# A change to a kernel

A Trainium2 kernel in raw Bass. Each change is traced through the code before it is run; then its result is given, and at the end why.

## The inputs

From the reference program:

~~~python
kernel_name = 'mk_seq_preln_d1_jaxref_r2_f092b4'
_drawn_inputs = setup_inputs
def setup_inputs(seed: int=0):
    np.random.seed(seed)
    _w = jnp.asarray
    def _L0_attn_setup():
        import jax, jax.numpy as jnp
        import numpy as np
        import math
        B, L, D, N = (8, 2048, 512, 16)
        key = jax.random.key(seed)
        k1, k2, k3, k4, k5, k6 = jax.random.split(key, 6)
        return {'x': jax.random.normal(k1, (B, L, D), dtype=jnp.float32), 'delta': jax.random.normal(k2, (D, N, 1), dtype=jnp.float32), 'alpha': jax.random.normal(k3, (D, N, 1), dtype=jnp.float32), 'beta': jax.random.normal(k4, (D, N, 1), dtype=jnp.float32), 'gamma': jax.random.normal(k5, (D, N), dtype=jnp.float32), 'omega': jax.random.normal(k6, (D,), dtype=jnp.float32)}
    _L0_attn_in = _L0_attn_setup()
    def _L0_ffn_setup():
        import jax, jax.numpy as jnp
        import numpy as np
        SL, BS, HS = (1024, 4, 512)
        FF = 2048
        E, RANK, TOPK = (8, 64, 2)
        key = jax.random.key(seed)
        ks = jax.random.split(key, 7)
        s = 0.02
        return {'x': jax.random.normal(ks[0], (SL, BS, HS), jnp.float32), 'expert_weights': jax.random.uniform(ks[1], (SL * BS, TOPK), jnp.float32), 'expert_indices': jax.random.randint(ks[2], (SL * BS, TOPK), 0, E).astype(jnp.int32), 'w1_A': jax.random.normal(ks[3], (E * RANK, HS), jnp.float32) * s, 'w1_B': jax.random.normal(ks[4], (E * RANK, FF), jnp.float32) * s, 'w2_A': jax.random.normal(ks[5], (E * RANK, FF), jnp.float32) * s, 'w2_B': jax.random.normal(ks[6], (E * RANK, HS), jnp.float32) * s}
    _L0_ffn_in = _L0_ffn_setup()
    _d = {'L0_attn_x': _L0_attn_in['x'], 'L0_attn_delta': _L0_attn_in['delta'], 'L0_attn_alpha': _L0_attn_in['alpha'], 'L0_attn_beta': _L0_attn_in['beta'], 'L0_attn_gamma': _L0_attn_in['gamma'], 'L0_attn_omega': _L0_attn_in['omega'], 'L0_ffn_expert_weights': _L0_ffn_in['expert_weights'], 'L0_ffn_expert_indices': _L0_ffn_in['expert_indices'], 'L0_ffn_w1_A': _L0_ffn_in['w1_A'], 'L0_ffn_w1_B': _L0_ffn_in['w1_B'], 'L0_ffn_w2_A': _L0_ffn_in['w2_A'], 'L0_ffn_w2_B': _L0_ffn_in['w2_B']}
    _x0 = _d['L0_attn_x']
    _d['L0_attn_x'] = jax.random.normal(jax.random.fold_in(jax.random.key(seed), 1), (8, 4096, 512), dtype=_x0.dtype)
    del _x0
    return _d
def setup_inputs(seed=0):
    import zlib
    import numpy as np
    out = dict(_drawn_inputs(seed))
    spreads = {}
    factors = {'L0_ffn_expert_weights': 8.0,
     'L0_ffn_w1_A': 8.0,
     'L0_ffn_w1_B': 8.0,
     'L0_ffn_w2_A': 8.0,
     'L0_ffn_w2_B': 8.0}
    for name, (base, spread) in spreads.items():
        noise = np.random.default_rng([zlib.crc32(name.encode()), seed]).standard_normal(out[name].shape)
        drawn = base * np.exp(spread * noise) if base else spread * noise
        out[name] = jnp.asarray(drawn.astype(out[name].dtype))
    for name, factor in factors.items():
        out[name] = (out[name] * factor).astype(out[name].dtype)
    return out
~~~

## The kernel

This version passes the check below. Parts that the changes do not touch are left out, as marked.

~~~python
from contextlib import ExitStack
import concourse.bass as bass
from concourse import mybir
F32 = mybir.dt.float32
I32 = mybir.dt.int32
ALU = mybir.AluOpType
ACT = mybir.ActivationFunctionType
AX_X = mybir.AxisListType.X
P = 128
FAR = 1e36
TINY = 1e-30
EPS = 1e-5
def wait(eng, sem, value):
    if isinstance(value, int) and value <= 0:
        return
    eng.wait_ge(sem, value)
def now(eng, *values):
    for v in values:
        if not isinstance(v, int):
            eng.compute_val(v)
def hold(eng, sem, value, met):
    now(eng, value)
    eng.wait_ge(met, 1)
    wait(eng, sem, value)
def build(nc, x, delta, alpha, beta, gamma, omega, ew, ei, w1a, w1b, w2a, w2b, out, ei_experts=8):
    B, L, D = x.shape
    N = gamma.shape[1]
    CH = L // P
    HB = P // CH
    NH = B // HB
    DG = D // P
    R = B * CH
    UC = P // N
    NU = D // UC
# ... lines 35 to 40 stand in the diff
    NI = P + N
    QB = UC // 2
    CR = 2 * P
    LR = 4
    LBUF = 4
    NL = P // LR
    LR2 = 2
# ... lines 48 to 54 stand in the diff
    RANK = w1a.shape[0] // E
    T = ei.shape[0]
    TK = ei.shape[1]
    FF = w1b.shape[1]
    ER = E * RANK
    KC = D // P
    FC = FF // P
    TT = T // P
    RT = (T * TK + E * (P - 1)) // P
    RT += RT % 2
    NOWHERE = 1 << 20
    assert T == L and PIECES % 4 == 0
    assert TK * TT == 2 * NK
    assert RT // 2 - 4 >= NL2 // 2 and TT * 4 == P and T <= HB * L
    assert T <= L and ER == D and RANK == 64 and TK == 2 and TT % 2 == 0 and FC % 4 == 0
    x_rows = x.rearrange("b (c s) d -> s (b c) d", s=P)
    o_rows = out.rearrange("b (c t) d -> (b c) t d", t=P)
    ctx = ExitStack()
    with ctx:
        def sb(name, shape, dt=F32):
# ... lines 75 to 87 stand in the diff
        far = sb("far", [P, CR + P])
        half = sb("half", [P, 2])
        carry = sb("carry", [P, 2, (UC + 1) * P])
        chunk_s = sb("chunk_s", [P, 2, P])
        shift_s = sb("shift_s", [P, 2, HB, CH])
        state = sb("state", [P, 2, P])
        mean = sb("mean", [P, R])
        var = sb("var", [P, R])
        rstd = sb("rstd", [P, R])
        rate = sb("rate", [P, NU])
        coef = sb("coef", [P, NU])
        ident = sb("ident", [P, P])
# ... lines 100 to 115 stand in the diff
        load1a = xb_all[:, 0:KC * D].rearrange("p (m d) -> p m d", m=KC)
        o = KC * D
        load2a = xb_all[:, o:o + KC * FF].rearrange("p (m f) -> p m f", m=KC)
        o += KC * FF
        w1at = xb_all[:, o:o + KC * ER].rearrange("p (k r) -> p k r", k=KC)
        assert o + KC * ER <= P * P
        w2bs = xb_all[:, 0:KC * D].rearrange("p (k d) -> p k d", k=KC)
        o = KC * D
        res_x, res_n, res_t, res_a, res_o = (
            xb_all[:, o + 2 * D * j:o + 2 * D * (j + 1)].rearrange("p (k d) -> p k d", k=2) for j in range(5))
# ... lines 126 to 131 left out
        ring2 = xb_all[:, o:o + 2 * LR2 * D].rearrange("p (k r d) -> p k r d", k=2, r=LR2)
        o += 2 * LR2 * D
        stats2 = xb_all[:, o:o + 6 * P].rearrange("p (r f) -> p r f", f=6)
        assert o + 6 * P <= 2 * P * P
        tok_x, tok_n = (xn_row[:, 2 * D * j:2 * D * (j + 1)].rearrange("p (k d) -> p k d", k=2) for j in range(2))
        tok_t, tok_a = (raw_row[:, 2 * D * j:2 * D * (j + 1)].rearrange("p (k d) -> p k d", k=2) for j in range(2))
        act_h = [raw_row.rearrange("p (f r) -> p f r", f=FC), cen_row.rearrange("p (f r) -> p f r", f=FC)]
        tok_x = xn_row[:, 0:2 * D].rearrange("p (k d) -> p k d", k=2)
        zeros_f = carry[:].rearrange("p k c -> p (k c)")[:, 0:D]
        slots_f = carry[:].rearrange("p k c -> p (k c)")[0:RT, D:D + P]
# ... lines 142 to 145 left out
        hot = carry_row[:, 0:3 * E * TT].rearrange("p (k e j) -> p k e j", k=3, e=E)
        o = 3 * E * TT
        rank_in = carry_row[:, o:o + E * TT].rearrange("p (e j) -> p e j", e=E)
        o += E * TT
# ... lines 150 to 152 left out
        o += E * TT
# ... lines 154 to 156 left out
        t_of = xn_row[0:1, D:D + RT * E].rearrange("p (t e) -> p t e", e=E)
        t_le = xn_row[0:1, D + RT * E:D + 2 * RT * E].rearrange("p (t e) -> p t e", e=E)
# ... lines 159 to 161 left out
        route_w = sb("route_w", [P, E, TT])
        small = sb("small", [P, 8, E])
        smalli = sb("smalli", [P, E], I32)
# ... lines 165 to 170 left out
        t_ef = sb("t_ef", [1, RT])
        t_e = sb("t_e", [1, RT], I32)
        slots_i = sb("slots_i", [RT, P], I32)
        slots = sb("slots", [P, RT], I32)
# ... lines 175 to 179 left out
        ps = ctx.enter_context(nc.psum_tensor("ps", [P, 8, 512], F32))
        s_par = sem("s_par")
        s_om = sem("s_om")
        s_const = sem("s_const")
        s_prep = sem("s_prep")
        s_tap = sem("s_tap")
        s_exp = sem("s_exp")
# ... lines 187 to 192 stand in the diff
        s_load2 = [sem(f"s_load2{k}") for k in range(2)]
        s_free2 = sem("s_free2")
        s_dv = sem("s_dv")
        s_std = sem("s_std")
        s_x = sem("s_x")
        s_w = sem("s_w")
        s_cen = sem("s_cen")
        s_raw = sem("s_raw")
        s_xn = sem("s_xn")
        s_loc = sem("s_loc")
# ... lines 203 to 245 left out
        s_rr = [sem(f"s_rr{k}") for k in range(2)]
        s_rx = [sem(f"s_rx{k}") for k in range(2)]
        s_rw = sem("s_rw")
        s_r1 = sem("s_r1")
        s_r2 = sem("s_r2")
# ... lines 251 to 257 stand in the diff
        block = ctx.enter_context(nc.Block())
        def tile_half(i):
            return (i // BT) % 2
        xb_row = xb[:].rearrange("p h a b -> p (h a) b")
        def unit_view(eng, i, k):
            row = tile_half(i) * P
            col = (i % BT) * KD + k * UC
            if not isinstance(i, int):
                row, col = eng.snap(row), eng.snap(col)
            return xb_row[:, bass.ds(row, P), bass.ds(col, UC)]
        def in_pairs(eng, n, step, later=None, lag=2):
            def pair(q):
                for k in range(2):
                    j = q * 2 + k
                    step(j, k)
                    if later is not None and not (isinstance(j, int) and j < lag):
# ... lines 274 to 279 left out
                for j in range(n - lag, n):
                    later(j, j % 2)
        def over_blocks(eng, g, step):
            step(g * NK, True, False)
            with eng.Fori(g * NK + 1, (g + 1) * NK - 1) as i:
# ... lines 285 to 291 stand in the diff
            def const(ins):
                nonlocal n
# ... lines 294 to 299 stand in the diff
            const(pool.memset(own[:], 1.0))
            const(pool.affine_select(out=own[:], in_=own[:], compare_op=ALU.is_ge, fill=0.0,
                                     base=0, pattern=[[-N, UC]], channel_multiplier=1))
            const(pool.affine_select(out=own[:], in_=own[:], compare_op=ALU.is_ge, fill=0.0,
# ... lines 304 to 311 stand in the diff
            const(pool.tensor_tensor(half[:], own[:, 0:2], own[:, 2:4], ALU.add))
            const(pool.tensor_tensor(half[:], half[:], own[:, 4:6], ALU.add))
            const(pool.tensor_tensor(half[:], half[:], own[:, 6:8], ALU.add))
            const(pool.tensor_scalar(half[:], half[:], -FAR, FAR, ALU.mult, ALU.add))
            cv = far[:, 0:CR].rearrange("p (j t) -> p j t", j=2)
            const(pool.iota(cv, pattern=[[0, 2], [1, P]], base=1, channel_multiplier=0,
                            allow_small_or_imprecise_dtypes=True))
            for j in range(2):
                const(pool.tensor_scalar(cv[:, j, :], cv[:, j, :], half[:, j:j + 1], None, ALU.max))
            const(pool.memset(far[:, CR:], float(P)))
            const(pool.memset(far[:, CR:].rearrange("p (b c) -> p b c", b=HB)[:, :, 0:1], FAR))
            const(pool.memset(shift_s[:], 0.0))
            const(pool.iota(e_of, pattern=[[1, E], [0, TT]], base=0, channel_multiplier=0,
                            allow_small_or_imprecise_dtypes=True))
            const(pool.iota(tok8[:], pattern=[[E, TT]], base=0, channel_multiplier=E * TT,
                            allow_small_or_imprecise_dtypes=True))
            const(pool.memset(ones, 1.0))
            const(pool.memset(tri, 1.0))
            const(pool.affine_select(out=tri, in_=tri, compare_op=ALU.is_gt, fill=0.0,
                                     base=0, pattern=[[1, P]], channel_multiplier=-1))
            const(pool.iota(t_of, pattern=[[1, RT], [0, E]], base=0, channel_multiplier=0,
                            allow_small_or_imprecise_dtypes=True))
            const(pool.memset(slots_i[:], NOWHERE))
            const(pool.memset(pick_g[:], NOWHERE))
            const(pool.memset(pick_s[:], NOWHERE))
            const(pool.memset(stage_p[:], NOWHERE))
            const(pool.memset(stage_r[:], NOWHERE))
            const(pool.memset(t_e[:], 0))
            def keep(q):
                for k in range(LBUF):
                    at = q * (LBUF * LR) + k * LR
                    if not isinstance(at, int):
                        at = pool.snap(at)
                    if isinstance(q, int):
                        pool.wait_ge(s_load[k], 16 * (q + 1))
                    else:
                        hold(pool, s_load[k], 16 * (q + 1), s_const)
                    pool.tensor_copy(xb_row[:, bass.ds(at, LR), :], loadbuf[:, k, :, 0:P]).then_inc(s_keep, 1)
            keep(0)
            with pool.Fori(1, NL // LBUF) as q:
# ... lines 352 to 357 left out
            def send(i, k):
                col = 2 * i + k
                if not isinstance(i, int):
                    col = pool.snap(col)
                wait(pool, s_scat[k], 16 * i)
                pool.tensor_copy(stage_p[:, k:k + 1], pos_col[:, bass.ds(col, 1)]).then_inc(s_stg, 1)
                pool.tensor_copy(stage_r[:, k:k + 1], row_col[:, bass.ds(col, 1)]).then_inc(s_stg, 1)
                hold(pool, s_stg, 2 * (2 * i + k + 1), s_const)
                pool.indirect_dma_start(
                    out=slot_d.rearrange("a b -> (a b)")[:, None],
# ... lines 368 to 373 stand in the diff
                        u = 2 * i + k
                        wait(pool, s_x, tiles_in(i, g))
                        wait(pool, s_xn, u - 1)
# ... lines 377 to 382 stand in the diff
            centres(0)
            for k in range(2):
                pool.wait_ge(s_td[k], 16 * (TT // 2))
            pool.wait_ge(s_sf, 3)
            pool.wait_ge(s_zero, 16 * TT)
            pool.wait_ge(s_zf, 2)
            def gather(t, k):
                tt = t if isinstance(t, int) else pool.snap(t)
                wait(pool, s_g[k], 16 * (t // 2))
                wait(pool, s_gt, t - 1)
                pool.tensor_copy(pick_g[:, k:k + 1], slots[:, bass.ds(tt, 1)]).then_inc(s_pg, 1)
                hold(pool, s_pg, t + 1, s_const)
                pool.indirect_dma_start(
                    out=route_a[:, k, :], out_offset=None, in_=a_d.rearrange("t (e r) -> (t e) r", e=E),
                    in_offset=bass.IndirectOffsetOnAxis(ap=pick_g[:, k:k + 1], axis=0),
                    bounds_check=T * E - 1, oob_is_err=False).then_inc(s_g[k], 16)
            def scatter(t, k):
                tt = t if isinstance(t, int) else pool.snap(t)
                wait(pool, s_s[k], 16 * (t // 2))
                pool.tensor_copy(pick_s[:, k:k + 1], slots[:, bass.ds(tt, 1)]).then_inc(s_pk, 1)
                hold(pool, s_pk, t + 1, s_const)
                wait(pool, s_y, t + 1)
                pool.indirect_dma_start(
                    out=r_d.rearrange("t (e r) -> (t e) r", e=E),
                    out_offset=bass.IndirectOffsetOnAxis(ap=pick_s[:, k:k + 1], axis=0),
                    in_=route_y[:, k, :], in_offset=None,
                    bounds_check=T * E - 1, oob_is_err=False).then_inc(s_s[k], 16)
# ... lines 410 to 418 left out
            with pool.Fori(3, RT // 2) as q:
# ... lines 420 to 423 left out
            scatter(RT - 3, 1)
            scatter(RT - 2, 0)
            scatter(RT - 1, 1)
# ... lines 427 to 429 left out
        def _(sp):
            def piece(g, t, j, per=PR):
                v = (t % 2) * P + j * per, g * P + j * per, (t % DG) * P
                return [a if isinstance(a, int) else sp.snap(a) for a in v]
            def load_tile(g, t, pieces, after=None, value=0, per=PR):
                for j in pieces:
                    r0, row, d0 = piece(g, t, j, per)
                    if after is not None:
                        wait(sp, after, value + 16 * (j + 1))
                    sp.dma_start(xb_row[:, bass.ds(r0, per), :], x_rows[:, bass.ds(row, per), bass.ds(d0, P)])\
                      .then_inc(s_x, 16)
            def store_tile(g, t, pieces):
                for j in pieces:
                    r0, _, d0 = piece(g, t, j)
                    sp.dma_start(o_rows[g * P:(g + 1) * P, j * PR:(j + 1) * PR, bass.ds(d0, P)],
                                 xb_row[:, bass.ds(r0, PR), :]).then_inc(s_out, 16)
            def store_rows(g, t, a, z, pieces, done):
                n, r0, d0 = P // pieces, (t % 2) * P, (t % DG) * P
                return [lambda j=j: sp.dma_start(
                    o_rows[g * P + a:g * P + z, j * n:(j + 1) * n, d0:d0 + P],
                    xb_row[a:z, r0 + j * n:r0 + (j + 1) * n, :]).then_inc(done, 16) for j in range(pieces)]
# ... lines 451 to 461 stand in the diff
                    read = (q - 1) * LBUF + k + 1
                    now(sp, read)
                    wait(sp, s_free, read)
                    wait(sp, s_keep, read)
                    sp.dma_start(loadbuf[:, k], x_rows[:, bass.ds(at, LR), :])\
# ... lines 467 to 495 stand in the diff
                for b in range(BT):
                    if not (first and g == 1 and b < 2):
                        load_weights(t * BT + b)
                    if b == 1 and not first:
                        wait(sp, s_ev, 2 * UT * t)
                    for j in range(2 * PIECES * (b - 1) // (BT - 1), 2 * PIECES * b // (BT - 1)):
                        if first and 0 <= j < PIECES:
                            load_tile(g, t + 1, [j])
                        elif not first and 0 <= j < PIECES:
                            store_tile(g, t - 1, [j])
                        elif PIECES <= j < 2 * PIECES and not first and not final:
                            load_tile(g, t + 1, [j - PIECES], s_out, 16 * PIECES * (t - 1))
                    if final and g == 0 and 4 <= b < 4 + len(weights):
                        if b == 4:
                            sp.wait_ge(s_out, 16 * PIECES * t)
                        for dst, src in weights[2 * (b - 4):2 * (b - 3)]:
                            sp.dma_start(dst, src).then_inc(s_wl, 16)
# ... lines 513 to 522 left out
            others = store_rows(0, DG - 1, CH, P, PIECES, s_out)
            sp.wait_ge(s_first, 32)
            for k in range(2):
                sp.wait_ge(s_scat[k], 16 * NK)
# ... lines 527 to 550 left out
            sp.wait_ge(s_out, 16 * PIECES * DG)
            def up_load(t, k):
                tt = t if isinstance(t, int) else sp.snap(t)
                e = sp.value_load(t_e[0:1, bass.ds(tt, 1)], min_val=0, max_val=E - 1)
                row = sp.snap(e * RANK)
                wait(sp, s_up, 4 * (t - 1))
                sp.dma_start(w1bs[:, k, :], w1b[bass.ds(row, RANK), :]).then_inc(s_wu[k], 16)
# ... lines 558 to 573 left out
            sp.wait_ge(s_dn, RT)
            tiles(1)
            for k in range(2):
                sp.wait_ge(s_s[k], 16 * (RT // 2))
            sp.wait_ge(s_out, 16 * PIECES * (NT - 1))
# ... lines 579 to 585 left out
            def res_store(j, k):
# ... lines 587 to 589 left out
                if not (isinstance(j, int) and j >= TT - 2):
                    sp.dma_start(res_x[:, k, :], one(x_tok, j + 2)).then_inc(s_rx[k], 16)
                if isinstance(j, int) and j == 0:
                    sp.wait_ge(s_ev, 2 * UT * NT)
                n = P // TT
                at = j * n if isinstance(j, int) else sp.snap(j * n)
                row = P + at if isinstance(j, int) else sp.snap(P + j * n)
                sp.dma_start(o_rows[P:2 * P, bass.ds(at, n), (DG - 1) * P:],
                             xb_row[:, bass.ds(row, n), :]).then_inc(s_out, 16)
# ... lines 599 to 601 left out
            sp.wait_ge(s_out, 16 * PIECES * (NT - 1) + 16 * TT)
        @block.scalar
        def _(act):
            act.wait_ge(s_par, 64)
            act.activation(par[:, 4, :], par[:, 0, :], ACT.Sigmoid).then_inc(s_prep, 1)
            act.activation(par[:, 5, :], par[:, 1, :], ACT.Sigmoid).then_inc(s_prep, 1)
            act.wait_ge(s_prep, 4)
            act.activation(par[:, 7, :], par[:, 6, :], ACT.Ln).then_inc(s_prep, 1)
            act.wait_ge(s_prep, 11)
            def table(i, h):
                ii = i if isinstance(i, int) else act.snap(i)
                wait(act, s_tap, i - 1)
# ... lines 614 to 635 stand in the diff
                                         .rearrange("p (d n) -> p d n", d=UC)[:, :, ::-1], ACT.Copy)
                ins.then_inc(s_cp, 1)
            act.wait_ge(s_const, NCONST)
            in_pairs(act, NK, table, table_out, lag=1)
            def deviations(g):
# ... lines 641 to 647 stand in the diff
                view = unit_view(act, i, k)
                for h in range(2):
                    wait(act, s_pe, QB * u + 2 * h + 2)
                    act.activation(view[:, :, 4 * h:4 * h + 4].rearrange("p t (b d) -> p b d t", d=2),
                                   ps[:, QB * k + 2 * h:QB * k + 2 * h + 2, 0:2 * NI]
                                   .rearrange("p b (d t) -> p b d t", t=NI)[:, :, :, 0:P],
                                   ACT.Copy).then_inc(s_ev, 1)
            def steps(i, first, final):
                for k in range(2):
                    u = 2 * i + k
                    col = 2 * (i % NK) + k
                    if not isinstance(i, int):
                        col = act.snap(col)
                    wait(act, s_pe, QB * (u - 1))
                    act.activation(carry[:, k, 0:CR + P], far[:], ACT.Exp, scale=rate[:, bass.ds(col, 1)])\
# ... lines 663 to 667 left out
                    act.activation(shift_s[:, k, :, 1:CH],
                                   ps[:, QB * k, 2 * NI:2 * NI + P]
                                   .rearrange("p (b c) -> p b c", b=HB)[:, :, 0:CH - 1],
                                   ACT.Copy, scale=coef[:, bass.ds(col, 1)]).then_inc(s_sh, 1)
            act.wait_ge(s_rt, NROUTE)
            over_blocks(act, 0, steps)
            evacuate(NK - 1, 1)
            def weights_out(c0, c1):
                for c in range(c0, c1):
                    dst = w1at[:, c, :] if c < KC else w2at[:, c - KC, 0:ER]
                    act.wait_ge(s_wt, c + 1)
                    act.activation(dst, ps[:, c % 2, :], ACT.Copy).then_inc(s_wc, 1)
# ... lines 680 to 683 left out
            def turned(j, k):
                wait(act, s_tt, j + 1)
                act.activation(tok_t[:, k, :], ps[:, k, :], ACT.Copy).then_inc(s_tc, 1)
            in_pairs(act, TT, deviation, turned, lag=1)
            def gelus(t, k):
                for b in range(4):
# ... lines 690 to 693 left out
                    act.activation(act_h[k][:, b * n4:(b + 1) * n4, :].rearrange("p f r -> p (f r)"),
                                   ps[:, b, :], ACT.Gelu).then_inc(s_ge, 1)
            act.wait_ge(s_out, 16 * PIECES * DG)
            weights_out(KC, KC + FC)
            def load2(n, k):
# ... lines 699 to 702 left out
                act.dma_start(ring2[:, k], x_rows[:, bass.ds(at, LR2), :]).then_inc(s_load2[k], 16)
# ... lines 704 to 719 left out
            def results(j, k):
                wait(act, s_r1, j + 1)
                act.activation(res_t[:, k, :], ps[:, 6 + k, :], ACT.Copy).then_inc(s_r2, 1)
            in_pairs(act, TT, results)
        @block.vector
        def _(dve):
            stats1 = raw_row[:, 0:6 * P].rearrange("p (r f) -> p r f", f=6)
            def row_stats(q):
                for k in range(LBUF):
                    wait(dve, s_load[k], 16 * (q + 1))
                    for r in range(LR):
# ... lines 731 to 733 left out
                        ins = dve.bn_stats(stats1[:, bass.ds(at, 1), :].rearrange("p a b -> p (a b)"),
                                           loadbuf[:, k, r, :])
                    ins.then_inc(s_free, 1)
            def row_stats_rest():
                with dve.Fori(3, NL // LBUF) as q:
                    row_stats(q)
                dve.wait_ge(s_free, NL)
            def row_stats2(n, k):
                wait(dve, s_load2[k], 16 * (n // 2 + 1))
                for r in range(LR2):
# ... lines 744 to 746 left out
                    ins = dve.bn_stats(stats2[:, bass.ds(at, 1), :].rearrange("p a b -> p (a b)"),
                                       ring2[:, k, r, :])
                ins.then_inc(s_free2, 1)
            def statistics(g, st_of):
                n = g * DV_STATS
                def chain(ins):
                    nonlocal n
                    n += 1
                    ins.then_inc(s_dv, 1)
# ... lines 756 to 759 left out
                chain(dve.tensor_scalar(m, m, 0.5, None, ALU.mult))
                chain(dve.tensor_tensor(r, st[:, 1, :], st[:, 4, :], ALU.subtract))
                chain(dve.tensor_tensor(r, r, r, ALU.mult))
                chain(dve.tensor_scalar(r, r, D / 4.0, None, ALU.mult))
                chain(dve.tensor_tensor(r, r, st[:, 2, :], ALU.add))
                chain(dve.tensor_tensor(r, r, st[:, 5, :], ALU.add))
                chain(dve.tensor_scalar(v, r, 1.0 / D, None, ALU.mult))
# ... lines 767 to 769 left out
            dve.wait_ge(s_prep, 2)
            dve.tensor_tensor(par[:, 6, :], par[:, 4, :], par[:, 5, :], ALU.mult).then_inc(s_prep, 1)
            dve.wait_ge(s_prep, 3)
            dve.tensor_scalar(par[:, 6, :], par[:, 6, :], -1.0, 1.0, ALU.mult, ALU.add).then_inc(s_prep, 1)
            dve.wait_ge(s_prep, 5)
            dve.tensor_scalar(par[:, 7, :], par[:, 7, :], -TINY, None, ALU.min).then_inc(s_prep, 1)
            dve.tensor_tensor(par[:, 4, :], par[:, 4, :], par[:, 2, :], ALU.mult).then_inc(s_prep, 1)
            dve.wait_ge(s_prep, 7)
            dve.tensor_scalar(par[:, 3, :], par[:, 3, :], (1.0 / N) ** 0.5, None, ALU.mult).then_inc(s_prep, 1)
            dve.wait_ge(s_prep, 8)
            dve.tensor_tensor(par[:, 4, :], par[:, 4, :], par[:, 3, :], ALU.mult).then_inc(s_prep, 1)
            row_stats(0)
# ... lines 782 to 791 stand in the diff
                    nonlocal n
                    n += 1
                    ins.then_inc(s_rt, 1)
                    dve.wait_ge(s_rt, n)
                def over_e(ap):
                    return ap[:, :, None].to_broadcast([P, E, TT])
                def over_t(ap):
                    return ap[:, None, :].to_broadcast([P, E, TT])
# ... lines 800 to 804 left out
                rt(dve.tensor_tensor(route_w[:], hot[:, 0], over_t(wgt[:, :, 0]), ALU.mult))
                rt(dve.tensor_tensor(tmp_e, hot[:, 1], over_t(wgt[:, :, 1]), ALU.mult))
                rt(dve.tensor_tensor(route_w[:], route_w[:], tmp_e, ALU.add))
                for e in range(E):
                    rt(dve.tensor_tensor_scan(rank_in[:, e, :], ones[:, 0:TT], hot[:, 2, e, :], 0.0,
                                              ALU.mult, ALU.add))
# ... lines 811 to 813 left out
                rt(dve.tensor_copy(small[:, 1, :], ps[:, 3, 0:E]))
                rt(dve.tensor_scalar(smalli[:], ps[:, 3, E:2 * E], float(P - 1), None, ALU.add))
                rt(dve.tensor_scalar(smalli[:], smalli[:], P.bit_length() - 1, None, ALU.arith_shift_right))
                rt(dve.tensor_copy(small[:, 2, :], smalli[:]))
                rt(dve.tensor_tensor_scan(small[:, 3, :], ones[:, 0:E], small[:, 2, :], 0.0, ALU.mult, ALU.add))
                rt(dve.tensor_tensor(small[:, 4, :], small[:, 3, :], small[:, 2, :], ALU.subtract))
                rt(dve.tensor_scalar(small[:, 4, :], small[:, 4, :], float(P), -1.0, ALU.mult, ALU.add))
# ... lines 821 to 839 left out
                rt(dve.tensor_scalar(t_ef[:], t_ef[:], float(E - 1), None, ALU.min))
# ... lines 841 to 851 left out
            def stage(g, i, k):
                u = 2 * i + k
                wait(dve, s_x, tiles_in(i, g))
                wait(dve, s_loc, u - 1)
                dve.tensor_copy(raw[:, k].rearrange("p d r -> p r d"), unit_view(dve, i, k)).then_inc(s_raw, 1)
                wait(dve, s_cen, u + 1)
                dve.tensor_tensor(xn[:, k], cen[:, k],
                                  rstd[:, g * P:(g + 1) * P][:, None, :].to_broadcast([P, UC, P]),
                                  ALU.mult).then_inc(s_xn, 1)
            def steps(g, i, first, final):
                for k in range(2):
# ... lines 863 to 865 left out
                    wait(dve, s_loc, u + 1)
                    wait(dve, s_tr, u)
                    dst = chunk_s[:, k, :].rearrange("p (d n) -> p d n", n=N)
                    src = ps[:, QB * k:QB * k + QB, 0:2 * NI].rearrange("p a (d m) -> p a d m", m=NI)[:, :, :, P:]
                    dve.tensor_copy(dst.rearrange("p (a d) n -> p a d n", d=2), src).then_inc(s_cs, 1)
                    wait(dve, s_sh, u + 1)
                    wait(dve, s_ca, u + 1)
                    wait(dve, s_pe, QB * (u - 1))
# ... lines 874 to 879 stand in the diff
            dve.memset(zeros_f, 0.0).then_inc(s_zf, 1)
            dve.memset(route_a, 0.0).then_inc(s_zf, 1)
            dve.wait_ge(s_slots, 16)
            dve.tensor_copy(slots_f, slots_i[:]).then_inc(s_sf, 1)
            dve.wait_ge(s_sf, 2)
            dve.tensor_copy(slots[:], ps[:, 4, 0:RT]).then_inc(s_sf, 1)
            def tokens(j, k):
# ... lines 887 to 889 left out
                hold(dve, s_ch, 2 * j + 1, s_const)
# ... lines 891 to 895 left out
                dve.tensor_scalar(tok_n[:, k, :], tok_x[:, k, :], tstat[:, k, 6:7], tstat[:, k, 9:10],
                                  ALU.subtract, ALU.mult).then_inc(s_tn, 1)
            def ranks(j, k):
                wait(dve, s_ta, j + 1)
                wait(dve, s_td[k], 16 * (j // 2))
                dve.tensor_copy(tok_a[:, k, :], ps[:, 2 + k, :]).then_inc(s_tb, 1)
            in_pairs(dve, TT, tokens, ranks)
            dve.wait_ge(s_out, 16 * PIECES * DG)
            dve.memset(w2at[:, :, ER:], 0.0).then_inc(s_zf, 1)
            def routes_in(t, k):
                wait(dve, s_gt, t + 1)
                wait(dve, s_up, 4 * (t - 1))
                dve.tensor_copy(route_t[0:RANK, k, :], ps[0:RANK, 6 + k, 0:P]).then_inc(s_gc, 1)
            def routes_out(t, k):
                wait(dve, s_dn, t + 1)
                wait(dve, s_s[k], 16 * (t // 2))
                dve.tensor_copy(route_y[:, k, :], ps[:, 4 + k, 0:RANK]).then_inc(s_y, 1)
# ... lines 913 to 928 left out
            routes_out(RT - 2, 0)
            routes_out(RT - 1, 1)
            stage(1, NK, 0)
            for k in range(2):
                dve.wait_ge(s_s[k], 16 * (RT // 2))
            over_blocks(dve, 1, lambda i, first, final: steps(1, i, first, final))
            def weigh(j, k):
                jj = j if isinstance(j, int) else dve.snap(j)
                wait(dve, s_rr[k], 16 * (j // 2 + 1))
                wait(dve, s_r1, j - 1)
                dve.tensor_tensor(res_n[:, k, :].rearrange("p (e r) -> p e r", e=E),
                                  res_a[:, k, :].rearrange("p (e r) -> p e r", e=E),
                                  route_w[:, :, bass.ds(jj, 1)].to_broadcast([P, E, RANK]),
                                  ALU.mult).then_inc(s_rw, 1)
            def finish(j, k):
# ... lines 944 to 946 left out
                dve.tensor_tensor(res_o[:, k, :], res_x[:, k, :], ps[:, 2 + k, :], ALU.add).then_inc(s_r4, 1)
            in_pairs(dve, TT, weigh, finish)
        @block.tensor
        def _(pe):
            pe.wait_ge(s_prep, 9)
            pe.wait_ge(s_const, NCONST)
            pe.transpose(ps[:, 2, 0:NU], par[:, 7, :], ident[0:NU, 0:NU])
            pe.transpose(ps[:, 2, NU:2 * NU], par[:, 4, :], ident[0:NU, 0:NU]).then_inc(s_tr, 1)
# ... lines 955 to 961 stand in the diff
                for k in range(2):
# ... lines 963 to 974 stand in the diff
            in_pairs(pe, NK, table)
            pe.wait_ge(s_cp, NK)
            def local(i, k):
                u = 2 * i + k
                wait(pe, s_xn, u + 1)
# ... lines 980 to 989 stand in the diff
                        o = ps[:, QB * k + b, NI * d:NI * (d + 1)]
                        pe.matmul(o[:, 0:P], raw[:, k, 2 * b + d, :], ident[:], start=(d == 0), stop=False,
# ... lines 992 to 1000 stand in the diff
                u = 2 * i + k
                wait(pe, s_st, u + 1)
                for b in range(QB):
                    o = ps[:, QB * k + b, 0:2 * NI].rearrange("p (d m) -> p d m", m=NI)[:, :, 0:P]
                    rows = slice(b * 2 * N, (b + 1) * 2 * N)
                    pe.matmul(o, state[rows, k, :], carry[rows, k, 0:CR].rearrange("p (d t) -> p d t", t=P),
                              start=False, stop=True, skip_group_check=True).then_inc(s_pe, 1)
            def steps(i, first, final):
                for k in range(2):
# ... lines 1010 to 1014 left out
                    pe.matmul(ps[:, QB * k, 2 * NI:2 * NI + P], chunk_s[:, k, :], ident[:], start=False, stop=True,
                              is_transpose=True, skip_group_check=True).then_inc(s_tr, 1)
            over_blocks(pe, 0, steps)
            between(NK - 1, 1)
            pe.wait_ge(s_ev, 2 * UT * DG)
            pe.wait_ge(s_wl, 16 * (1 + KC))
            def turn_weights(c0, c1):
                for c in range(c0, c1):
                    wait(pe, s_wc, c - 1)
                    for m in range(KC):
                        src = load1a[:, m, c * P:(c + 1) * P] if c < KC \
                            else load2a[:, m, (c - KC) * P:(c - KC + 1) * P]
                        ins = pe.transpose(ps[:, c % 2, m * P:(m + 1) * P], src, ident[:])
                    ins.then_inc(s_wt, 1)
            turn_weights(0, KC)
            pe.wait_ge(s_sf, 1)
            pe.transpose(ps[:, 4, 0:RT], slots_f, ident[0:RT, 0:RT]).then_inc(s_sf, 1)
            pe.wait_ge(s_wc, KC)
            def turn(j, k, src, bank, s_in, s_done):
                wait(pe, s_in, j + 1)
                for c in range(KC):
                    ins = pe.transpose(ps[:, bank + k, c * P:(c + 1) * P], src[:, k, c * P:(c + 1) * P], ident[:])
                ins.then_inc(s_done, 1)
            def product(j, k, turned, w, s_in, s_freed, s_done):
                wait(pe, s_in, j + 1)
                wait(pe, s_freed, j - 1)
                for c in range(KC):
                    ins = pe.matmul(ps[:, 2 + k, :], turned[:, k, c * P:(c + 1) * P], w[:, c, :],
                                    start=(c == 0), stop=(c == KC - 1))
                ins.then_inc(s_done, 1)
# ... lines 1045 to 1052 left out
            def turn_route(t, k):
                hold(pe, s_g[k], 16 * (t // 2 + 1), s_const)
                pe.transpose(ps[0:RANK, 6 + k, 0:P], route_a[:, k, :], ident[:]).then_inc(s_gt, 1)
            def up(t, k):
                wait(pe, s_gc, t + 1)
                wait(pe, s_wu[k], 16 * (t // 2 + 1))
                for b in range(4):
                    wait(pe, s_ge, 4 * (t - 1) + b + 1)
                    for f in range(FC // 4):
                        c = b * (FC // 4) + f
                        ins = pe.matmul(ps[:, b, f * P:(f + 1) * P], w1bs[:, k, c * P:(c + 1) * P],
                                        route_t[0:RANK, k, :], start=True, stop=True)
                    ins.then_inc(s_up, 1)
            def down(t, k):
                tt = t if isinstance(t, int) else pe.snap(t)
                e = pe.value_load(t_e[0:1, bass.ds(tt, 1)], min_val=0, max_val=E - 1)
                col = pe.snap(e * RANK)
                wait(pe, s_y, t - 1)
                for c in range(FC):
                    if c % (FC // 4) == 0:
                        wait(pe, s_ge, 4 * t + c // (FC // 4) + 1)
                    ins = pe.matmul(ps[:, 4 + k, 0:P], act_h[k][:, c, :], w2at[:, c, bass.ds(col, P)],
                                    start=(c == 0), stop=(c == FC - 1))
                ins.then_inc(s_dn, 1)
# ... lines 1077 to 1095 left out
            pe.wait_ge(s_y, RT)
# ... lines 1097 to 1114 left out
        args.append(nc.dram_tensor(name, a.shape, _mybir.dt.from_np(a.dtype), kind="ExternalInput").ap())
# ... lines 1116 to 1120 left out
~~~

## The check

Each version is built for the chip and then run in the instruction-level simulator with its race detector on. The run must end, and the outputs must be finite and agree with the reference within bounds. A version can fail by a data race, a semaphore race, a deadlock, NaN or inf, wrong values, a read of memory that it has not written, or a refusal by the build. The simulator fills memory that was never written with NaN and refuses most reads of bytes that still belong to an earlier tile.

## Change 1, to the kernel above

~~~diff
--- before.py
+++ after.py
@@ -35,6 +35,7 @@
     UT = P // UC
     KD = 2 * UC
     NK = D // KD
+    SB = KD // 2
     BT = UT // 2
     NT = NH * DG
     NB = NT * BT
@@ -48,7 +49,7 @@
     NL2 = P // LR2
     PIECES = 16
     PR = P // PIECES
-    WL = 5
+    WL = 4
     ZR = P // 4
     assert UC == 8 and NH == 2 and HB * NH == B and NL % LBUF == 0
     E = ei_experts
@@ -75,13 +76,14 @@
             return ctx.enter_context(nc.sbuf_tensor(name, shape, dt))
         def sem(name):
             return ctx.enter_context(nc.semaphore(name))
-        taps_d = nc.dram_tensor("taps_d", [NK, P + ZR, KD], F32).ap()
+        taps_d = nc.dram_tensor("taps_d", [NK, SB, P + ZR, 2], F32).ap()
         decay_d = nc.dram_tensor("decay_d", [NK, P, N, KD], F32).ap()
         a_d = nc.dram_tensor("a_d", [T, ER], F32).ap()
         r_d = nc.dram_tensor("r_d", [T, ER], F32).ap()
         slot_d = nc.dram_tensor("slot_d", [RT, P], I32).ap()
         xb = sb("xb", [P, 2, P, P])
-        wb = sb("wb", [P, 2, NI, KD])
+        wb = sb("wb", [P, 2, SB, NI, 2])
+        dk = sb("dk", [P, 2, N * KD])
         raw = sb("raw", [P, 2, UC, P])
         cen = sb("cen", [P, 2, UC, P])
         xn = sb("xn", [P, 2, UC, P])
@@ -100,16 +102,15 @@
         own = sb("own", [P, UC])
         back = sb("back", [P, P])
         decay = sb("decay", [P, 4, P])
-        last = sb("last", [1, P])
-        om = sb("om", [1, D])
+        own_coef = sb("own_coef", [P, 4, UC])
+        om = sb("om", [P, NU, 2])
         eps = sb("eps", [P, 1])
         raw_row = raw[:].rearrange("p k d r -> p (k d r)")
         cen_row = cen[:].rearrange("p k d r -> p (k d r)")
         xn_row = xn[:].rearrange("p k d r -> p (k d r)")
         par = cen_row[0:NU, 0:8 * P].rearrange("p (a b) -> p a b", a=8)
-        taps = cen_row[:, 8 * P:8 * P + D].rearrange("p (k d) -> p k d", k=NK)
-        zero = cen_row[:, 12 * P:12 * P + D].rearrange("p (k d) -> p k d", k=NK)
-        coef8 = xn_row[:, 0:D].rearrange("p (u d) -> p u d", u=NU)
+        turned_taps = cen_row[0:SB // 2, 8 * P:16 * P].rearrange("p (h k i d) -> p h k i d", h=2, k=2, d=2)
+        zero = xn_row[:, D + 2 * RT * E:D + 2 * RT * E + 4 * ZR].rearrange("p (a z) -> p a z", a=2)
         loadbuf = xb[:, 1].rearrange("p a b -> p (a b)")[:, D * N:].rearrange("p (k r d) -> p k r d", k=LBUF, r=LR)
         decays = xb[:, 1].rearrange("p a b -> p (a b)")[:, 0:D * N].rearrange("p (k n d) -> p k n d", k=NK, n=N)
         xb_all = xb[:].rearrange("p h a b -> p (h a b)")
@@ -187,6 +188,9 @@
         s_cp = sem("s_cp")
         s_tab = sem("s_tab")
         s_dec = sem("s_dec")
+        s_tapd = [sem(f"s_tapd{k}") for k in range(2)]
+        s_dk = sem("s_dk")
+        s_wd = sem("s_wd")
         s_keep = sem("s_keep")
         s_load = [sem(f"s_load{k}") for k in range(LBUF)]
         s_free = sem("s_free")
@@ -251,7 +255,7 @@
         s_r3 = sem("s_r3")
         s_r4 = sem("s_r4")
         s_r5 = [sem(f"s_r5{k}") for k in range(2)]
-        NCONST = 32
+        NCONST = 31
         NROUTE = 47
         QS = 2 + NL2 // 2
         DV_STATS = 9
@@ -285,7 +289,7 @@
                 step(i, False, False)
             step((g + 1) * NK - 1, False, True)
         def tiles_in(i, g):
-            return 16 + (i // BT) * 16 * PIECES + g * 16 * (TT - PIECES)
+            return (i // BT) * 16 * PIECES + g * 16 * (TT - PIECES)
         @block.gpsimd
         def _(pool):
             n = 0
@@ -294,6 +298,7 @@
                 n += 1
                 ins.then_inc(s_const, 1)
                 pool.wait_ge(s_const, n)
+            const(pool.memset(om[:], 0.0))
             const(pool.memset(ident[:], 1.0))
             const(pool.affine_select(out=ident[:], in_=ident[:], compare_op=ALU.is_equal, fill=0.0,
                                      base=0, pattern=[[-1, P]], channel_multiplier=1))
@@ -304,8 +309,6 @@
                                      base=N - 1, pattern=[[N, UC]], channel_multiplier=-1))
             const(pool.iota(back[:], pattern=[[-1, P]], base=P - 1, channel_multiplier=0,
                             allow_small_or_imprecise_dtypes=True))
-            const(pool.memset(last[:], 0.0))
-            const(pool.memset(last[:, P - 1:P], 1.0))
             const(pool.memset(zero, 0.0))
             const(pool.memset(eps[:], EPS))
             const(pool.memset(wb[:], 0.0))
@@ -368,6 +371,15 @@
                     out_offset=bass.IndirectOffsetOnAxis(ap=stage_p[:, k:k + 1], axis=0),
                     in_=stage_r[:, k:k + 1], in_offset=None,
                     bounds_check=RT * P - 1, oob_is_err=False).then_inc(s_scat[k], 16)
+            def place_decays(i):
+                h = i % 2
+                if not isinstance(i, int):
+                    h = pool.snap(h)
+                dst = wb[:, bass.ds(h, 1)].rearrange("p h s m d -> p (h s) m d")[:, :, 0:N, :]
+                src = dk[:, bass.ds(h, 1)].rearrange("p h (n s d) -> p (h s) n d", s=SB, d=2)
+                wait(pool, s_loc, 2 * (i - 1))
+                wait(pool, s_dk, 16 * (i + 1))
+                pool.tensor_copy(dst, src).then_inc(s_wd, 1)
             def centres(g):
                 def centre(i, first, final):
                     for k in range(2):
@@ -377,6 +389,8 @@
                         pool.tensor_tensor(cen[:, k].rearrange("p d r -> p r d"), unit_view(pool, i, k),
                                            mean[:, g * P:(g + 1) * P][:, :, None].to_broadcast([P, P, UC]),
                                            ALU.subtract).then_inc(s_cen, 1)
+                        if k == 0:
+                            place_decays(i)
                         if g == 0:
                             send(i, k)
                 over_blocks(pool, g, centre)
@@ -451,11 +465,12 @@
             for j, a in enumerate((delta, alpha, beta)):
                 sp.dma_start(par[:, j, :], a.rearrange("(u d) n o -> u (d n o)", d=UC)).then_inc(s_par, 16)
             sp.dma_start(par[:, 3, :], gamma.rearrange("(u d) n -> u (d n)", d=UC)).then_inc(s_par, 16)
-            sp.dma_start(om[:], omega.rearrange("(a d) -> a d", a=1)).then_inc(s_om, 16)
             sp.dma_start(idx[:], ei.rearrange("(p j) k -> p j k", p=P)).then_inc(s_idx, 16)
             sp.dma_start(wgt[:], ew.rearrange("(p j) k -> p j k", p=P)).then_inc(s_idx, 16)
             for k in range(LBUF):
                 sp.dma_start(loadbuf[:, k], x_rows[:, k * LR:(k + 1) * LR, :]).then_inc(s_load[k], 16)
+            sp.wait_ge(s_const, 1)
+            sp.dma_start(om[0:SB // 2], omega.rearrange("(u s d) -> s u d", d=2, s=SB // 2)).then_inc(s_om, 16)
             with sp.Fori(1, NL // LBUF) as q:
                 for k in range(LBUF):
                     at = sp.snap(q * (LBUF * LR) + k * LR)
@@ -467,29 +482,33 @@
                         .then_inc(s_load[k], 16)
             sp.wait_ge(s_const, NCONST)
             sp.dma_start(slot_d, slots_i[:]).then_inc(s_slot0, 16)
-            sp.wait_ge(s_cp, NK)
-            sp.dma_start(taps_d[:, P:P + ZR, :].rearrange("k i d -> i k d"), zero[0:ZR]).then_inc(s_tab, 16)
+            sp.dma_start(taps_d.rearrange("k s i d -> (k s) i d")[:, P:P + ZR, :]
+                         .rearrange("(a p) i d -> p a (i d)", p=P), zero).then_inc(s_tab, 16)
             sp.wait_ge(s_tab, 16)
             sp.wait_ge(s_keep, NL)
-            sp.dma_start(taps_d[:, 0:P, :].rearrange("k i d -> i k d"), taps).then_inc(s_x, 16)
-            sp.wait_ge(s_x, 16)
+            for k in range(2):
+                sp.wait_ge(s_tapd[k], 16 * (NK // 2))
             sp.wait_ge(s_dec, 16 * NK)
             def load_weights(i):
                 kb, h = i % NK, i % 2
                 if not isinstance(i, int):
                     kb, h = sp.snap(kb), sp.snap(h)
-                dst = wb[:, bass.ds(h, 1)].rearrange("p h m d -> p (h m) d")
-                row = taps_d[bass.ds(kb, 1)].rearrange("k i d -> k (i d)")
-                dec = decay_d[bass.ds(kb, 1)].rearrange("k s n d -> (k s) n d")
-                loads, read = 16 * WL * i, 2 * (i - 1)
-                now(sp, loads, read)
+                dst = wb[:, bass.ds(h, 1)].rearrange("p h s m d -> p (h s) (m d)")
+                row = taps_d[bass.ds(kb, 1)].rearrange("k s i d -> k (s i d)")
+                dec = decay_d[bass.ds(kb, 1)].rearrange("k s n d -> (k s) (n d)")
+                loads, read, placed = 16 * WL * i, 2 * (i - 1), i - 1
+                near = 16 * i
+                now(sp, loads, read, placed, near)
                 wait(sp, s_w, loads)
                 wait(sp, s_loc, read)
                 for s0 in range(0, P, P // 4):
                     reach = P - s0
-                    src = bass.AP(row.tensor, row.offset + s0 * KD, [[KD, P // 4], [1, reach * KD]])
-                    sp.dma_start(dst[s0:s0 + P // 4, N:N + reach, :], src).then_inc(s_w, 16)
-                sp.dma_start(dst[:, 0:N, :], dec).then_inc(s_w, 16)
+                    src = bass.AP(row.tensor, row.offset + s0 * 2,
+                                  [[2, P // 4], [2 * (P + ZR), SB], [1, 2 * reach]])
+                    sp.dma_start(dst[s0:s0 + P // 4, :, 2 * N:2 * (N + reach)], src).then_inc(s_w, 16)
+                wait(sp, s_wd, placed)
+                wait(sp, s_dk, near)
+                sp.dma_start(dk[:, bass.ds(h, 1)].rearrange("p h m -> p (h m)"), dec).then_inc(s_dk, 16)
             weights = [(load1a, w1a.rearrange("(m p) d -> p m d", p=P))]
             weights += [(load2a[:, m, :], w2a[m * P:(m + 1) * P, :]) for m in range(KC)]
             def tile(g, t, first, final):
@@ -614,22 +633,27 @@
                 for k in range(2):
                     col = 2 * i + k
                     col = col if isinstance(col, int) else act.snap(col)
+                    act.activation(own_coef[:, 2 * h + k, :], own[:], ACT.Copy, scale=coef[:, bass.ds(col, 1)])
                     act.activation(decay[:, 2 * h + k, :], back[:], ACT.Exp, scale=rate[:, bass.ds(col, 1)])\
                        .then_inc(s_exp, 1)
-            def decays_out(i):
+            def decays_out(i, h):
                 ii = i if isinstance(i, int) else act.snap(i)
                 dst = decay_d[bass.ds(ii, 1)].rearrange("k s n d -> s k (n d)")
                 src = decays[:, bass.ds(ii, 1)].rearrange("p k n d -> p k (n d)")
                 wait(act, s_cp, i + 1)
                 act.dma_start(dst, src).then_inc(s_dec, 16)
+                act.dma_start(taps_d[bass.ds(ii, 1), :, 0:P, :].rearrange("z (k s) i d -> s (z k) (i d)", k=2),
+                              turned_taps[:, h].rearrange("p k i d -> p k (i d)")).then_inc(s_tapd[h], 16)
             def table_out(i, h):
                 if not (isinstance(i, int) and i == 0):
-                    decays_out(i - 1)
+                    decays_out(i - 1, 1 - h)
                 ii = i if isinstance(i, int) else act.snap(i)
                 wait(act, s_tap, i + 1)
-                act.activation(taps[:, bass.ds(ii, 1), :].rearrange("p k d -> p (k d)"), ps[:, 4 * h, 0:KD],
-                               ACT.Copy)
+                wait(act, s_tapd[h], 16 * (i // 2))
                 for k in range(2):
+                    act.activation(turned_taps[:, h, k].rearrange("p i d -> p d i"),
+                                   ps[0:SB // 2, 4 * h, 2 * k * P:2 * (k + 1) * P].rearrange("p (d i) -> p d i", d=2),
+                                   ACT.Copy)
                     dst = decays[:, bass.ds(ii, 1), :, k * UC:(k + 1) * UC].rearrange("p k n d -> p (k n) d")
                     ins = act.activation(dst.rearrange("p n d -> p d n"),
                                          ps[:, 4 * h + 1, k * P:(k + 1) * P]
@@ -641,7 +665,7 @@
                 act.wait_ge(s_dv, (g + 1) * DV_STATS - 1)
                 act.activation(rstd[:, g * P:(g + 1) * P], var[:, g * P:(g + 1) * P], ACT.Sqrt,
                                bias=eps[:, 0:1]).then_inc(s_std, 1)
-            decays_out(NK - 1)
+            decays_out(NK - 1, 1)
             deviations(0)
             def evacuate(i, k):
                 u = 2 * i + k
@@ -782,10 +806,7 @@
             dve.wait_ge(s_tr, 1)
             dve.tensor_copy(rate[:], ps[:, 2, 0:NU]).then_inc(s_prep, 1)
             dve.tensor_copy(coef[:], ps[:, 2, NU:2 * NU]).then_inc(s_prep, 1)
-            dve.wait_ge(s_prep, 11)
             dve.wait_ge(s_const, NCONST)
-            dve.tensor_tensor(coef8, coef[:][:, :, None].to_broadcast([P, NU, UC]),
-                              own[:][:, None, :].to_broadcast([P, NU, UC]), ALU.mult).then_inc(s_prep, 1)
             def routing():
                 n = 0
                 def rt(ins):
@@ -874,6 +895,7 @@
                     dve.tensor_tensor_scan(state[:, k, :], carry[:, k, CR:CR + P],
                                            shift_s[:, k].rearrange("p b c -> p (b c)"), 0.0,
                                            ALU.mult, ALU.add).then_inc(s_st, 1)
+            dve.wait_ge(s_keep, NL)
             stage(0, 0, 0)
             over_blocks(dve, 0, lambda i, first, final: steps(0, i, first, final))
             dve.wait_ge(s_pe, QB * UT * DG)
@@ -955,7 +977,6 @@
             pe.wait_ge(s_rt, 16)
             pe.matmul(ps[:, 3, 0:E], tri, small[:, 0, :], start=True, stop=True)
             pe.matmul(ps[:, 3, E:2 * E], ones, small[:, 0, :], start=True, stop=True).then_inc(s_rp, 1)
-            pe.wait_ge(s_prep, 12)
             pe.wait_ge(s_om, 16)
             def table(i, h):
                 wait(pe, s_cp, i - 1)
@@ -963,12 +984,12 @@
                     u = 2 * i + k
                     wait(pe, s_exp, u + 1)
                     col = u if isinstance(u, int) else pe.snap(u)
-                    o0 = u * UC if isinstance(u, int) else pe.snap(u * UC)
-                    o = ps[:, 4 * h, k * UC:(k + 1) * UC]
-                    pe.matmul(o, decay[:, 2 * h + k, :],
-                              coef8[:, bass.ds(col, 1), :].rearrange("p a b -> p (a b)"),
-                              start=True, stop=False, skip_group_check=True)
-                    pe.matmul(o, last[:], om[:, bass.ds(o0, UC)],
+                    o = ps[0:SB // 2, 4 * h, 2 * k * P:2 * (k + 1) * P].rearrange("p (d i) -> p d i", d=2)
+                    for d in range(2):
+                        pe.matmul(o[:, d, :], own_coef[:, 2 * h + k, d::2], decay[:, 2 * h + k, :],
+                                  start=(k == 0 and d == 0), stop=False, skip_group_check=True)
+                    pe.matmul(o[:, :, P - 1], ident[:, 0:SB // 2],
+                              om[:, bass.ds(col, 1), :].rearrange("p u d -> p (u d)"),
                               start=False, stop=True, skip_group_check=True)
                     ins = pe.transpose(ps[:, 4 * h + 1, k * P:(k + 1) * P], decay[:, 2 * h + k, :], ident[:])
                 ins.then_inc(s_tap, 1)
@@ -980,10 +1001,11 @@
                 wait(pe, s_raw, u + 1)
                 if k == 0:
                     wait(pe, s_w, 16 * WL * (i + 1))
+                    wait(pe, s_wd, i + 1)
                 h = i % 2
                 if not isinstance(i, int):
                     h = pe.snap(h)
-                w = wb[:, bass.ds(h, 1)].rearrange("p h m d -> p (h m) d")
+                w = wb[:, bass.ds(h, 1)].rearrange("p h s m d -> p (h s) m d")
                 for b in range(QB):
                     wait(pe, s_ev, 2 * (u - 2) + b // 2 + 1)
                     for d in range(2):
@@ -992,9 +1014,7 @@
                                   is_transpose=True, skip_group_check=True)
                     for d in range(2):
                         o = ps[:, QB * k + b, NI * d:NI * (d + 1)]
-                        c = k * UC + 2 * b + d
-                        ins = pe.matmul(o[:, ::-1], xn[:, k, 2 * b + d, :],
-                                        w[:, :, c:c + 1].rearrange("p m d -> p (m d)"),
+                        ins = pe.matmul(o[:, ::-1], xn[:, k, 2 * b + d, :], w[:, k * QB + b, :, d],
                                         start=False, stop=(d == 1), skip_group_check=True)
                 ins.then_inc(s_loc, 1)
             def between(i, k):
~~~

### Trace

1. The diff, in order.
- Sizes: `SB = KD // 2` = 8; `WL` goes from 5 to 4.
- `taps_d` becomes [32, 8, 160, 2]; `wb` becomes [P, 2, 8, 144, 2]; `dk` [P, 2, 256] is new.
- `last` and `coef8` go; `own_coef` [P, 4, 8] is new; `om` becomes [P, 64, 2].
- `turned_taps` is placed in `cen_row[0:4, 1024:2048]`; `zero` moves to `xn_row` from D+2·RT·E.
- Semaphores `s_tapd[2]`, `s_dk` and `s_wd` are added; `NCONST` becomes 31; `tiles_in` loses its 16.
- Pool: `om` memset and `place_decays`. SP: later `om` load, new `zero` DMA, new `load_weights`.
- ACT: `own_coef`, turned taps and their DMA. DVE: `coef8` removed, `wait_ge(s_keep, NL)` added.
- PE: new table matmuls, an `s_wd` wait, and a new `w` view.

2. Counts. Two `last` memsets leave and one for `om` enters, so 32 becomes 31. `om` is the first const; SP does `wait_ge(s_const, 1)` before loading `om[0:SB // 2]`, so the load cannot be overtaken by the memset. Rows 4 to 127 stay zero and are written. PE has `s_const` NCONST and `s_om` 16. `s_prep` now ends at 11, and the printed waits for 12 are removed; ACT still waits for 11, which covers `rate` and `coef`.

3. Space. `wb` keeps 4608 floats per partition. `dk` adds 2048 B, `own_coef` 128 B and `om` 512 B; the old `om` (2048 B, reserved on every partition) and `last` (512 B) go. Growth is 128 B.

4. Table matmuls. `own_coef[:, 2h+k, d::2]` is [128, 4] and `decay` [128, 128], giving [4, 128]: row s, column j is the sum of coef·decay for channel 2s+d. The third matmul uses `ident[:, 0:4]` with `om` [128, 2], adding omega[8u+2s+d] at tap 127. This matches the old `last` product. Both k take 256 floats each, exactly the 512 of bank 4h.

5. Does one start suffice? `start=(k == 0 and d == 0)` clears the written-bits of the whole bank in that quadrant. The other three regions find clear bits and overwrite; the omega product lands on set bits and adds. The Trainium skill's PSUM page gives exactly this rule. The decay transposes go to bank 4h+1, so they do not clear these bits.

6. Slots of the table. At i, ACT rewrites `own_coef[2h+k]` after `s_tap` ≥ i-1, meaning table i-2 is done. It precedes the `s_exp` instruction on a FIFO engine. PE waits `s_cp` ≥ i-1 before reusing banks 4h and 4h+1; the increment sits on the last ACT copy of both. At i=0 and 1 there is nothing to reuse; i=31 waits for 30.

7. `turned_taps`. The DMA for i-1 uses half 1-h after `s_cp` ≥ i. Before writing half h at i, ACT waits `s_tapd[h]` ≥ 16·(i//2): i=2 needs 16, from table 0, and i=31 needs 240, from the fifteen earlier odd tables. Only one DMA per semaphore is in flight, so partial counts cannot mix. The last `decays_out(NK - 1, 1)` has the right parity. SP then waits 256 on each. The DRAM index k·4+s with d is channel 8k+2s+d, as required.

8. `zero`. RT = 71 rounded up to 72, so it spans columns 1664 to 1792 of 2048. The visible `t_le` ends at 1664. The destination is 256 rows of 64 floats, equal to [128, 2, 64], and does not overlap the tap writes. Other names on the unprinted lines cannot be checked.

9. `load_weights`. Partition s0+p reads from tap s0+p with steps 2, 320 and 1; the last tap touched is 127+31 = 158 of 160. The destination is [32, 8, 2·reach], the same size. Four DMAs per block agree with WL = 4. Tails beyond reach keep the memset zeros.

10. `dk` and `place_decays`. The source is viewed n, s, d as [128, 8, 16, 2], equal to the destination, and its merge `(h s)` has h of size 1. The old `w[:, :, c:c+1]` merge also joined a size-one axis across unrelated steps. Pool writes m 0 to 15 while the DMAs write m from 16. Both operands are SBUF, legal for GpSimd.

11. Order of `dk`. SP load i waits `s_wd` ≥ i-1 (block i-2 copied) and `s_dk` ≥ 16i. Pool waits `s_dk` ≥ 16(i+1) and `s_loc` ≥ 2(i-1). PE waits `s_w` ≥ 64(i+1) and `s_wd` ≥ i+1. For i=2: SP wants s_wd 1, Pool wants s_loc 2, both from block 0. For i=63 the same relation holds.

12. Deadlock? Pool now stops at block i until SP loads it. At b=1 SP waits for evacuation of tile t-1, after loading block 8t+1; that evacuation needs nothing from block 8t+2. SP's new `s_wd` wait is implied by its `s_loc` wait. Blocks 32 and 33 are loaded on unprinted lines; their waits are met once half 0 finishes.

13. `tiles_in` now gives 0 for the first tile, so what guards aliases that the 16 guarded? `cen[:, 1]` overlays `turned_taps`. In `centre(0)`, `place_decays(0)` runs between k=0 and k=1 and waits `s_dk` 16; SP issues that load only after both `s_tapd` totals, so the overwrite is ordered. `cen[:, 0]` overlays `par`, whose last PE reads precede DVE's `s_tr` wait and the statistics. `xn[:, 1]` over `zero` waits `s_cen` 2, after that same gate and `s_tab`.

14. First tile contents: Pool's `keep` writes `xb_row`. DVE now has `dve.wait_ge(s_keep, NL)` before `stage(0, 0, 0)`. Pool's own first centre reads the same rows and used to get this through `s_x`. The lines between the `keep` loop and `send` are left out, so whether a self-wait stands there is open. Same partitions sit on the same Q7 core, so no cross-core read arises, but that alone does not prove the detector satisfied.

15. Counts for later tiles: tile 1 needs 256 and has 16 pieces; block 32 needs 1024+256 = 768+512. These are met exactly without the taps DMA.

16. `local`. `w[:, k * QB + b, :, d]` is channel 8k+2b+d, as the old `c`, with 144 columns at step 2. The values are unchanged.

17. Weighing: no printed line shows a fault. The riskiest new access is the `cen[:, 1]` write over `turned_taps`, closed by `wait(pool, s_dk, 16 * (i + 1))` behind the `s_tapd` waits. The remaining doubt is Pool's read of its own last `keep` rows. The forecast is a pass, with a race as the alternative.

Verdict before the run: it passes the check (chance of passing: 68 in 100).

### Result

The version failed with a data race.

~~~text
RaceCondition: Single-core race (core 0)
READ(xb) without proper synchronization with prior op WRITE(xb) which is Pool instruction #66, but this READ is only synchronized with Pool instructions through #65.
Prior Instruction I-135 :  PL TensorCopy out=[dt.float32@xb_set:R[Pool_tmp_142][[32768, 128], [1, 512]]] in=[dt.float32@xb_set+24576:[[32768, 128], [512, 4], [1, 128]]]  update:S[s_keep]++1
Current Instruction I-182 :  PL TensorTensor wait:S[s_dv]>=9 out=[dt.float32@cen_set:[[2048, 128], [1, 128], [128, 8]]] in=[dt.float32@xb_set:[[32768, 128], [128, 128], [1, 8]], dt.float32@mean_set:[[256, 128], [1, 128], [0, 8]]] op=AluOpType.subtract  update:S[s_cen]++1
~~~

## Trying a fix

Step 14 left this open. I-135 is Pool's last `keep` copy and I-182 its first `centre` subtraction, which waits only for `s_dv` 9. Removing 16 from `tiles_in` dropped the ordering; Pool needs `s_keep` at `NL`, as `dve` has.

~~~diff
--- before.py
+++ after.py
@@ -395,4 +395,5 @@
                             send(i, k)
                 over_blocks(pool, g, centre)
+            pool.wait_ge(s_keep, NL)
             centres(0)
             for k in range(2):
~~~

All 32 `keep` copies precede the new wait in Pool's program and add 1 each, so it can be met and completes instruction #66 before the first read. It adds no space and no count. DVE already has the matching wait. The remaining risk is a second fault behind the first, above all unprinted aliases of `zero` in `xn_row` beyond `t_le`, or the new `place_decays` handshake. Chance of passing: 82 in 100.

The patched version passed the check.

The pass confirms that Pool lacked an order behind its `keep` copies. The wait cures it; since the first centre reads every row of the tile, all 32 copies are needed and no overlap is given up. The patched version was not run on a chip. One reading is off: "I-135 is Pool's last `keep` copy", but its input offset 24576 is slot k=0, so it is the first of a round of four, likely copy 29. The forecast's aliases beyond `t_le` were a guess at left-out lines.

## Why change 1 failed

The rule, from the message, is that program order on Pool does not complete a write before a later read. Before the change, `s_x` ≥ 16 came from the taps DMA, which SP issued after `sp.wait_ge(s_keep, NL)`. What is left are the load waits: the load for q=7, k=3 waits for 6·4+3+1 = 28 copies. The Trainium skill's GPSIMD page tells of stale reads where a different Q7 core wrote the partitions in the Pool instruction before. Here the copy and the subtraction both start at partition 0, so each core reads partitions that it wrote itself, and whether a chip would go wrong is not shown.

The trace in hindsight. Step 14 found the place: Pool's first centre "used to get this through `s_x`". It then argued from "Same partitions sit on the same Q7 core", which bears on the chip and not on a checker that asks for a semaphore, and left the matter open. Step 17 rated this a doubt and forecast a pass; the patched version shows that the doubt was the fault. Step 17 was also wrong to call the `cen[:, 1]` write the riskiest new access: that write was ordered, and the riskier one was the read of `xb`.

The printed code offered more. The change adds `dve.wait_ge(s_keep, NL)` for the DVE reader of the same rows, while no such line is added for Pool. The load waits cover 28 of the 32 copies, a count that step 14 did not make. `place_decays(0)` comes after the k=0 subtraction, so its `s_dk` wait, which follows SP's `s_keep` wait, arrives too late for that read.

Step 13 asked what the removed 16 guarded, but tested only the `cen` and `xn` aliases; `xb` came up in step 14 and was not closed there.

To carry over. When a change moves a DMA off a semaphore or lowers a wait's count, list each engine that relied on what the issuer had waited for, including the engine that wrote the data. Where no other wait still orders such a reader behind all the writes that it reads, give it one, even for a Pool read of earlier Pool writes.
